# A change to a kernel

A Trainium2 kernel in Tile for eight cores. Each change is traced through the code before it is run; then its result is given, and at the end why.

## The inputs

From the reference program:

~~~python
kernel_name = 'mk_flamingo_gated_d1_seqx_r4_7792cc'
~~~

The reference program's inputs, by name, type and shape, before any split over the cores:

~~~text
x: bfloat16 [16, 128, 1024]
ctx_4096: bfloat16 [16, 128, 1024]
g_xattn: bfloat16 [1]
g_ffn: bfloat16 [1]
L0_xattn_Wq: bfloat16 [1024, 1024]
L0_xattn_Wk: bfloat16 [1024, 256]
L0_xattn_Wv: bfloat16 [1024, 256]
L0_xattn_Wo: bfloat16 [1024, 1024]
L0_ffn_W_gate: bfloat16 [2752, 1024]
L0_ffn_W_up: bfloat16 [2752, 1024]
L0_ffn_W_down: bfloat16 [1024, 2752]
~~~

## The kernel

This version passes the check below.

~~~python
from contextlib import ExitStack
from concourse import bass, mybir
from concourse.libnrt import (
    PhysicalAddress,
    get_dma_mask_from_physical,
    logical_to_physical_core_id,
)
BF = mybir.dt.bfloat16
F32 = mybir.dt.float32
AF = mybir.ActivationFunctionType
ALU = mybir.AluOpType
AX = mybir.AxisListType
ET = mybir.EngineType
GROUPS = [list(range(8))]
ALL8 = ("core_a", "core_b", "hbm")
FS = 344
ROWS = [128, 128, 88]
ORDER = [(b, hq, p) for hq in range(2) for b in range(2) for p in range(2)]
N_ARMS = 512
ORDER_OF_WORK = """
pm1 Q1a A1 A0 pm0 Q2a pm2 Q1b Q2b R1 B1 A2 R0 Qc1a Q3a Qc2a B0 Q3b C0 R2 m0 X0 A3 m1 Q0a Q0b
Qc3a B2 f02 f06 e0 C1 X1 R3 Qc0a A6 B3 V0a V0b f00 m2 f03 e1 A5 R6 C2 X2 m3 f05 Vc0 D0 D1 V1a R5
C3 e2 A4 X3 r0 r1 E0 B5 V1b E1 T00 R4 e3 C5 m5 X5 A7 f01 t00a f13 Vc1 B4 B6 D2 W000 f04 e5 C4
f07 R7 m6 m4 X4 D3 B7 W001 C6 r2 E2 e4 C7 X6 D4 r3 E3 D5 f17 m7 X7 T10 f12 e6 W010 r4 r5 E4 e7
E5 T01 D6 t10v D7 W011 f11 f15 t01a W002 W003 W012 f16 r6 f14 r7 E7 E6 T11 W013 x00 W110 W111
W100 W101 y00 t11a W102 W103 W112 x01 y01 g0 f10 s0 a0 Y01 Y00 S5 W113 x10 z01v S4 z00a G0 G3 G2
y10 x11 y11 g1 s1 a1 Y10 S5cv Y11 G1 S4cv z10a z11v
"""
EPS = 1e-5
LAST = [(0, 0, [512]), (0, 512, [512]), (1, 0, [256]), (1, 256, [256]), (1, 512, [256]), (1, 768, [128, 128])]
def input_shard_spec():
    return {
        "x": (ALL8, None, None),
        "ctx_4096": (ALL8, None, None),
        "L0_ffn_W_gate": (ALL8, None),
        "L0_ffn_W_up": (ALL8, None),
        "L0_ffn_W_down": (ALL8, None),
    }
def kernel(tc, ins, outs):
    nc = tc.nc
    x, ctx = ins["x"], ins["ctx_4096"]
    wq, wk, wv, wo = (ins["L0_xattn_W" + c] for c in "qkvo")
    wg, wu, wd = (ins["L0_ffn_W_" + c] for c in ("gate", "up", "down"))
    out = outs[0]
    with (
        tc.sbuf_pool(name="big", bufs=1) as big,
        tc.sbuf_pool(name="small", bufs=1) as small,
        tc.sbuf_pool(name="rot", bufs=2) as rot,
        ExitStack() as stack,
    ):
        body(tc, nc, stack, big, small, rot, x, ctx, wq, wk, wv, wo, wg, wu, wd,
             ins["g_xattn"], ins["g_ffn"], out)
def body(tc, nc, stack, big, small, rot, x, ctx, wq, wk, wv, wo, wg, wu, wd, g1, g2, out):
    pe, dve, act, pool, sp = nc.tensor, nc.vector, nc.scalar, nc.gpsimd, nc.sync
    def at(shape, off, name, dt=BF):
        return big.tile(shape, dt, name=name, offset=off)
    OW = [0, 32768, 65536]
    ctx_s = at([128, 2, 1024], 69632, "ctx_s")
    ctxT = at([128, 8, 256], 73728, "ctxT")
    xn = at([128, 2, 1024], 77824, "xn")
    xnT = at([128, 8, 256], 81920, "xnT")
    wk_s = at([128, 8, 256], 88064, "wk_s")
    wv_s = at([128, 8, 256], 92160, "wv_s")
    wq_r = at([128, 8, 1024], 49152, "wq_r")
    wq_s = at([128, 8, 2, 4, 4, 32], 96256, "wq_s")
    wo_s = at([128, 8, 1024], 112640, "wo_s")
    ngu = [at([128, 2, -(-n // 32), 256], 135168 + 4096 * i, f"ngu{i}") for i, n in enumerate(ROWS)]
    ndr = at([128, 8, 88], 150528, "ndr")
    sgu = [at([128, 16 * n], 151936 + 4096 * i, f"sgu{i}") for i, n in enumerate(ROWS)]
    sd = at([128, 22, 128], 163456, "sd")
    x_s = at([128, 2, 1024], 169088, "x_s")
    qT = at([128, 2, 2, 4, 128], 173184, "qT")
    kT = at([128, 2, 256], 177280, "kT")
    V = at([128, 2, 8, 34], 178304, "V")
    x1 = at([128, 2, 1024], 187648, "x1", F32)
    act.preload_act_table_set("natural_log_exp_and_others")
    gb = small.tile([128, 2], BF, name="gb")
    act.dma_start(out=gb[:, 0:1], in_=g1[None, :].to_broadcast([128, 1]))
    act.dma_start(out=gb[:, 1:2], in_=g2[None, :].to_broadcast([128, 1]))
    for b in range(2):
        sp.dma_start(out=x_s[:, b, :], in_=x[b])
    for b in range(2):
        sp.dma_start(out=ctx_s[:, b, :], in_=ctx[b])
    sp.dma_start(out=wk_s[:], in_=wk[:, :].rearrange("(k p) n -> p k n", p=128))
    wqv = wq[:, :].rearrange("(k p) n -> p k n", p=128)
    for i, ks in ((0, slice(0, 4)), (0, slice(4, 8)), (1, slice(0, 8))):
        sp.dma_start(out=wq_r[:, ks, i * 512:(i + 1) * 512], in_=wqv[:, ks, i * 512:(i + 1) * 512])
    sp.dma_start(out=wv_s[:], in_=wv[:, :].rearrange("(k p) n -> p k n", p=128))
    def blocks(i):
        if i < 2:
            return [(64 * c + 32 * i, 32 * c) for c in range(4)]
        return [(256, 0), (288, 32), (312, 56)]
    def load_share(i):
        for j, src in enumerate((wg, wu)):
            for c, (row, _) in enumerate(blocks(i)):
                sp.dma_start(out=ngu[i][:, j, c, :],
                             in_=src[row:row + 32, :].rearrange("f (q e) -> q f e", q=4))
    load_share(0)
    wdv = wd[:, :].rearrange("d (r f) -> d r f", f=FS)
    sp.dma_start(out=ndr[:], in_=wdv[:, :, 256:344])
    wov = wo[:, :].rearrange("(k p) n -> p k n", p=128)
    for ks in (slice(0, 4), slice(4, 8)):
        sp.dma_start(out=wo_s[:, ks, :], in_=wov[:, ks, :])
    load_share(1)
    load_share(2)
    ident = small.tile([128, 128], BF, name="ident")
    pool.memset(ident[:], 0.0)
    pool.affine_select(out=ident[:], in_=ident[:], compare_op=ALU.not_equal, fill=1.0,
                       base=0, pattern=[[-1, 128]], channel_multiplier=1)
    eps = small.tile([128, 1], F32, name="eps")
    dve.memset(eps[:], EPS)
    dve.memset(V[:, :, :, 32:33], 1.0)
    mbuf = [small.tile([128, 4, 32], BF, name=f"mbuf{u}") for u in range(8)]
    for u in range(8):
        (pool if u > 1 else dve).memset(mbuf[u][:], 0.0)
    N = {}
    def stats(src, b, i, tag):
        if ("st", tag, b) not in N:
            N["st", tag, b] = rot.tile([128, 2, 6], F32, name="st" + tag)
        dve.bn_stats(out=N["st", tag, b][:, i, :], in_=src[:, b, i * 512:(i + 1) * 512])
    def aggr(b, tag):
        mv = N["mv", tag, b] = rot.tile([128, 2], F32, name="mv" + tag)
        dve.bn_aggr(out=mv[:], in_=N["st", tag, b][:].rearrange("p a c -> p (a c)"))
    def rstd(b, tag):
        mv = N["mv", tag, b]
        rs = N["rs", tag, b] = rot.tile([128, 1], F32, name="rs" + tag)
        act.activation(out=rs[:], in_=mv[:, 1:2], func=AF.Ln, bias=eps[:])
        act.activation(out=rs[:], in_=rs[:], func=AF.Exp, scale=-0.5)
    def apply(src, dst, b, tag):
        dve.tensor_scalar(out=dst[:, b, :], in0=src[:, b, :], scalar1=N["mv", tag, b][:, 0:1],
                          scalar2=N["rs", tag, b][:], op0=ALU.subtract, op1=ALU.mult)
    def half_transposed(src, dst, b, c, copy):
        t = pt([128, 4, 128], BF)
        for k in range(4 * c, 4 * c + 4):
            cols = (src[:, b, :].rearrange("p (d k) -> p k d", k=8)[:, k, :] if src is x2n
                    else src[:, b, k * 128:(k + 1) * 128])
            pe.transpose(t[:, k % 4, :], cols, ident[:])
        copy(out=dst[:, 4 * c:4 * c + 4, b * 128:(b + 1) * 128], in_=t[:])
    def transposed(src, dst, b, copies=(dve.tensor_copy, act.copy)):
        for c, copy in enumerate(copies):
            half_transposed(src, dst, b, c, copy)
    attn = at([128, 2, 1024], 199936, "attn")
    attnT = at([128, 8, 256], 69632, "attnT")
    x2n = at([128, 2, 1024], 88064, "x2n")
    x2nT = at([128, 8, 256], 195840, "x2nT")
    tg = small.tile([128, 2], F32, name="tg")
    WGU = [at([128, 8, 2, 8, n], OW[i], f"WGU{i}") for i, n in enumerate(ROWS)]
    WD = [at([128, 8, 11, 128], (88064, 112640)[i], f"WD{i}") for i in range(2)]
    pp = stack.enter_context(tc.psum_pool(name="pp", bufs=3))
    pw = stack.enter_context(tc.psum_pool(name="pw", bufs=1))
    early = tc.psum_pool(name="early", bufs=4)
    pools = [early.__enter__()]
    def pt(shape, dt=F32):
        return pools[-1].tile(shape, dt, name="p")
    idle = small.tile([128, 512], BF, name="idle")
    dve.memset(idle[:], 0.0)
    def warm(n, t=None):
        t = t or pt([128, 512])
        for _ in range(n):
            pe.matmul(t[:], lhsT=idle[:, 0:128], rhs=idle[:], start=True, stop=True)
    with tc.manual_schedule(engines={ET.PE, ET.DVE, ET.Activation}):
        warm(8)
        sel = small.tile([128, 4, 128], BF, name="sel")
        sel1 = small.tile([128, 4], F32, name="sel1")
        dve.tensor_reduce(out=sel1[:], in_=ident[:].rearrange("p (h r) -> p r h", h=4)[:, 0:4, :],
                          axis=AX.X, op=ALU.add)
        dve.tensor_copy(out=sel[:], in_=sel1[:].unsqueeze(2).to_broadcast([128, 4, 128]))
        def k_proj(hq):
            t = pt([128, 256])
            for k in range(8):
                pe.matmul(t[:], lhsT=wk_s[:, k, hq * 128:(hq + 1) * 128], rhs=ctxT[:, k, :],
                          start=k == 0, stop=k == 7)
            act.copy(out=kT[:, hq, :], in_=t[:])
        def v_proj(b, hq):
            t = pt([128, 128])
            for k in range(8):
                pe.matmul(t[:], lhsT=ctxT[:, k, b * 128:(b + 1) * 128], rhs=wv_s[:, k, hq * 128:(hq + 1) * 128],
                          start=k == 0, stop=k == 7)
            act.copy(out=V[:, b, 4 * hq:4 * hq + 4, 0:32], in_=t[:].rearrange("p (h d) -> p h d", d=32))
        for b in range(2):
            stats(x_s, b, 0, "a")
            stats(x_s, b, 1, "a")
            if b:
                transposed(ctx_s, ctxT, 0)
            aggr(b, "a")
            rstd(b, "a")
        apply(x_s, xn, 0, "a")
        gf = small.tile([128, 2], F32, name="gf")
        dve.tensor_scalar(out=gf[:], in0=gb[:], scalar1=20.0, scalar2=-20.0, op0=ALU.min, op1=ALU.max)
        act.activation(out=gf[:], in_=gf[:], func=AF.Exp, scale=2.0)
        transposed(ctx_s, ctxT, 1)
        apply(x_s, xn, 1, "a")
        transposed(xn, xnT, 0)
        dve.tensor_scalar(out=gf[:], in0=gf[:], scalar1=1.0, scalar2=None, op0=ALU.add)
        dve.reciprocal(out=gf[:], in_=gf[:])
        dve.tensor_scalar(out=tg[:], in0=gf[:], scalar1=-2.0, scalar2=1.0, op0=ALU.mult, op1=ALU.add)
        k_proj(0)
        transposed(xn, xnT, 1)
        k_proj(1)
        def q_permute(hq, ks, gs=range(4)):
            src = wq_r[:, ks, hq * 512:(hq + 1) * 512].rearrange(
                "p k (h g d) -> p k h g d", h=4, g=4)
            for g in gs:
                (dve if g < 2 else pool).tensor_copy(
                    out=wq_s[:, ks, hq, g, :, :], in_=src[:, :, :, g, :])
        def q_proj(hq, g):
            t = pt([128, 256])
            for k in range(8):
                pe.matmul(t[:], lhsT=wq_s[:, k, hq, g, :, :].rearrange("p h d -> p (h d)"),
                          rhs=xnT[:, k, :], start=k == 0, stop=k == 7)
                if k == 3:
                    yield
            (act.copy if g % 2 or hq else dve.tensor_copy)(
                out=qT[:, hq, :, g, :], in_=t[:].rearrange("p (b q) -> p b q", b=2))
            yield
        def flip_gu(i, j, only=None):
            n = ROWS[i]
            rows = sgu[i][:, 0:16 * n].rearrange("p (j k f) -> p j k f", j=2, k=8)
            src = ngu[i][:, j].rearrange("p c (d k) -> p c k d", k=8)
            for c, (_, f) in enumerate(blocks(i)):
                if only in (None, c):
                    dve.transpose(out=rows[:, j, :, f:f + 32], in_=src[:, c, :, :])
        def load_d():
            view = wd[:, :].rearrange("(a c) (r f) -> a c r f", c=4, f=FS)
            for q in range(4):
                sp.dma_start(out=ndm[32 * q:32 * q + 32], in_=view[:, :, :, 64 * q:64 * q + 64])
        def flip_d(i, c):
            dve.transpose(out=sd[:, 8 * i:8 * i + 8, :].rearrange("p r (a c) -> p c r a", c=4)[:, c],
                          in_=ndm[:, c, :, 32 * i:32 * i + 32])
        def spread(qs):
            t = pt([128, 128 * len(qs)], BF)
            for n, q in enumerate(qs):
                c = (q - 16) * 128 if q < 21 else 576
                pe.transpose(t[:, n * 128:(n + 1) * 128],
                             ndr[:].rearrange("p r f -> p (r f)")[:, c:c + 128], ident[:])
            copy = (yield) or act.copy
            copy(out=sd[:, qs[0]:qs[-1] + 1, :], in_=t[:].rearrange("p (n c) -> p n c", c=128))
            yield
        def send_gu(*pieces):
            send([(WGU[i][:].rearrange("p r j k f -> p r (j k f)"), sgu[i][:, 0:16 * ROWS[i]])
                  for i in pieces])
        def send(pairs):
            views = [(d, s_) for d, s_ in pairs]
            with tc.collective(replica_groups=GROUPS, shared_outs=[d for d, _ in views],
                               sems=len(views)) as cc:
                incs = [cc.remote_dma_broadcast_einops(d, s_, remote_sem=cc.sems[n],
                                                       repeat="R p c -> S p R c")
                        for n, (d, s_) in enumerate(views)]
                for n, (d, _) in enumerate(views):
                    cc.wait_inc(cc.sems[n], incs[n], acquire=[d])
        def gate_up(t, lhs, cols):
            for gu in range(2):
                for k in range(8):
                    pe.matmul(t[:, gu, cols], lhsT=lhs(gu, k),
                              rhs=x2nT[:, k, cols], start=k == 0, stop=k == 7)
        def piece(i, q):
            return lambda gu, k: WGU[i][:, q, gu, k, :]
        ps_pool = tc.psum_pool(name="ps", bufs=2)
        if True:
            U = {}
            def parts(u):
                b, hq, p = ORDER[u]
                hs = [2 * p, 2 * p + 1]
                return b, hq, p, hs, [slice(32 * h, 32 * h + 32) for h in hs]
            def A(u):
                b, hq, p, hs, prs = parts(u)
                s = ps.tile([128, 2, 512], F32, name="s")
                for g in range(4):
                    for i, pr in enumerate(prs):
                        pe.matmul(s[:, i, g * 128:(g + 1) * 128], lhsT=qT[pr, hq, b, g, :],
                                  rhs=kT[pr, hq, b * 128:(b + 1) * 128],
                                  start=True, stop=True, tile_position=(pr.start, 0))
                U[u, "s"] = s
            def R(u):
                b, hq, p, hs, prs = parts(u)
                s = U[u, "s"]
                dve.tensor_reduce(out=mbuf[u][:, hs[0]:hs[0] + 2, 0:4],
                                  in_=s[:].rearrange("p h (g k) -> p h g k", g=4),
                                  axis=AX.X, op=ALU.max, negate=True)
            def B(u):
                mt = pt([128, 128], BF)
                pe.transpose(mt[:], mbuf[u][:].rearrange("p a c -> p (a c)"), ident[:])
                U[u, "mt"] = mt
            def m(u):
                mt = U[u, "mt"]
                mT = rot.tile([128, 128], BF, name="mT")
                act.copy(out=mT[:], in_=mt[:])
                U[u, "m"] = mT
            def C(u):
                b, hq, p, hs, prs = parts(u)
                st_ = U[u, "st"] = ps.tile([128, 2, 512], F32, name="s")
                for i, pr in enumerate(prs):
                    pe.matmul(st_[:, i, :], lhsT=kT[pr, hq, b * 128:(b + 1) * 128],
                              rhs=qT[pr, hq, b, :, :].rearrange("p g q -> p (g q)"),
                              start=True, stop=False, tile_position=(pr.start, 0))
            def X(u):
                b, hq, p, hs, prs = parts(u)
                mT, st_ = U[u, "m"], U[u, "st"]
                for g in range(4):
                    for i, pr in enumerate(prs):
                        pe.matmul(st_[:, i, g * 128:(g + 1) * 128], lhsT=sel[pr, g, :],
                                  rhs=mT[pr, :], start=False, stop=g == 3,
                                  tile_position=(pr.start, 0))
            def e(u):
                st_ = U[u, "st"]
                P = at([128, 2, 4, 128], 179392 + 2048 * (u % 4), f"P{u}")
                act.activation(out=P[:].rearrange("p h g q -> p h (g q)"), in_=st_[:],
                               func=AF.Exp, scale=32.0 ** -0.5)
                U[u, "P"] = P
            def O(u):
                if (u, "o") not in U:
                    U[u, "o"] = pt([128, 512])
                return U[u, "o"][:, 0:264].rearrange("p (e d) -> p e d", d=33)
            def D(u):
                b, hq, p, hs, prs = parts(u)
                P = U[u, "P"]
                o = O(u)
                for e in range(8):
                    pe.matmul(o[:, e, :], lhsT=P[:, e // 4, e % 4, :],
                              rhs=V[:, b, hq * 4 + hs[e // 4], 0:33], start=True, stop=True)
            def r(u):
                o = O(u)
                rc = U[u, "rc"] = rot.tile([128, 8], F32, name="rc")
                dve.reciprocal(out=rc[:], in_=o[:, :, 32])
            def E(u):
                b, hq, p, hs, prs = parts(u)
                o, rc = O(u), U[u, "rc"]
                c0 = hq * 512 + p * 256
                dve.tensor_tensor(
                    out=attn[:, b, c0:c0 + 256].rearrange("p (e d) -> p e d", d=32),
                    in0=o[:, :, 0:32], in1=rc[:].unsqueeze(2).to_broadcast([128, 8, 32]),
                    op=ALU.mult)
            def wo_tile(b, f):
                if b == f:
                    return pw.tile([128, 512], F32, name="w")[:]
                return ps.tile([128, 2, 512], F32, name="s")[:, 0, :]
            def W(b, f, n):
                if n == 0:
                    U[b, f, "w"] = wo_tile(b, f)
                for k in (2 * n, 2 * n + 1):
                    pe.matmul(U[b, f, "w"], lhsT=attnT[:, k, b * 128:(b + 1) * 128],
                              rhs=wo_s[:, k, f * 512:(f + 1) * 512], start=k == 0, stop=k == 7)
            def x(b, f):
                sl = slice(f * 512, (f + 1) * 512)
                dve.scalar_tensor_tensor(out=x1[:, b, sl], in0=U[b, f, "w"], scalar=tg[:, 0:1],
                                         in1=x_s[:, b, sl], op0=ALU.mult, op1=ALU.add)
            def V_(b, n):
                if n == 0:
                    U[b, "v"] = pt([128, 256])
                for k in range(4 * n, 4 * n + 4):
                    pe.matmul(U[b, "v"][:], lhsT=ctxT[:, k, b * 128:(b + 1) * 128], rhs=wv_s[:, k, :],
                              start=k == 0, stop=k == 7)
            def Vc(b):
                act.copy(out=V[:, b, :, 0:32], in_=U[b, "v"][:].rearrange("p (h d) -> p h d", d=32))
            def Q(g, n):
                if n == 0:
                    U[g, "q"] = pt([128, 256])
                for k in range(4 * n, 4 * n + 4):
                    pe.matmul(U[g, "q"][:], lhsT=wq_s[:, k, 1, g, :, :].rearrange("p h d -> p (h d)"),
                              rhs=xnT[:, k, :], start=k == 0, stop=k == 7)
            def Qc(g, copy):
                copy(out=qT[:, 1, :, g, :], in_=U[g, "q"][:].rearrange("p (b q) -> p b q", b=2))
            def T(src, dst, b, c):
                t = U[b, c, "t"] = pt([128, 4, 128], BF)
                for k in range(4 * c, 4 * c + 4):
                    cols = (src[:, b, :].rearrange("p (d k) -> p k d", k=8)[:, k, :] if src is x2n
                            else src[:, b, k * 128:(k + 1) * 128])
                    pe.transpose(t[:, k % 4, :], cols, ident[:])
            def tc_(dst, b, c, copy):
                copy(out=dst[:, 4 * c:4 * c + 4, b * 128:(b + 1) * 128], in_=U[b, c, "t"][:])
            def run(steps):
                for f in steps:
                    next(f)
            q0 = [q_proj(0, g) for g in range(4)]
            q_permute(0, slice(0, 4))
            run([q0[0], q0[1], q0[2]])
            q_permute(0, slice(4, 8))
            run([q0[0], q0[1], q0[2]])
            run([q0[3], q0[3]])
            early.__exit__(None, None, None)
            pools.append(pp)
            ps = ps_pool.__enter__()
            left = {0: 8, 1: 8}
            def flip(i, k):
                flip_gu(i, k // 4, k % 4)
                left[i] -= 1
                if not left[i]:
                    send_gu(i)
            S = {4: spread([16, 17, 18, 19]), 5: spread([20, 21])}
            first, pf = [], None
            engine = {"a": act.copy, "v": dve.tensor_copy}
            for op in ORDER_OF_WORK.split():
                c, arg = op[0], op[1:]
                if op in ("pm1", "pm2"):
                    q_permute(1, slice(0, 4) if op == "pm1" else slice(4, 8), (1,))
                elif op == "pm0":
                    q_permute(1, slice(0, 8), (0, 2, 3))
                elif c in "ARBmCXeDrE":
                    {"A": A, "R": R, "B": B, "m": m, "C": C, "X": X, "e": e, "D": D, "r": r, "E": E}[c](int(arg))
                elif op[:2] == "Vc":
                    Vc(int(op[2]))
                elif c == "V":
                    V_(int(op[1]), "ab".index(op[2]))
                elif op[:2] == "Qc":
                    Qc(int(op[2]), engine[op[3]])
                elif c == "Q":
                    Q(int(op[1]), "ab".index(op[2]))
                elif c in "TY":
                    T(*((attn, attnT) if c == "T" else (x2n, x2nT)), int(op[1]), int(op[2]))
                elif c in "tz":
                    tc_(attnT if c == "t" else x2nT, int(op[1]), int(op[2]), engine[op[3]])
                elif c == "W":
                    W(*map(int, arg))
                elif c == "x":
                    x(*map(int, arg))
                elif c == "y":
                    stats(x1, int(op[1]), int(op[2]), "b")
                elif c == "g":
                    aggr(int(arg), "b")
                elif c == "s":
                    rstd(int(arg), "b")
                elif c == "a":
                    apply(x1, x2n, int(arg), "b")
                elif c == "f":
                    flip(*map(int, arg))
                elif c == "S":
                    if len(op) == 2:
                        next(S[int(op[1])])
                    else:
                        S[int(op[1])].send(engine[op[3]])
                elif c == "G":
                    if pf is None:
                        ps_pool.__exit__(None, None, None)
                        pf = stack.enter_context(tc.psum_pool(name="pf", bufs=4))
                    first.append(pf.tile([128, 2, 256], F32, name="f"))
                    gate_up(first[-1], piece(0, len(first) - 1), slice(0, 128))
        hT = at([128, 22, 256], 173184, "hT")
        pool.memset(hT[0:64, 21, :], 0.0)
        def swish(t, j):
            gs = rot.tile([128, 256], BF, name="gs", bufs=3)
            act.activation(out=gs[:], in_=t[:, 0, :], func=AF.Silu)
            dve.tensor_tensor(out=hT[:, j, :], in0=gs[:], in1=t[:, 1, :], op=ALU.mult)
        for q in range(4):
            gate_up(first[q], piece(0, q), slice(128, 256))
            swish(first[q], q)
            if q < 2:
                flip_gu(2, q)
        send_gu(2)
        WH = at([128, 8, 1408], 137216, "WH")
        def gather_rest(gu, ks):
            src = WGU[2][:, :, gu, ks, :].rearrange("p r k f -> p k r f")
            dve.tensor_copy(out=WH[:, ks, 640 * gu:640 * gu + 616].rearrange("p k (r f) -> p k r f", f=88),
                            in_=src[:, :, 0:7, :])
            dve.tensor_copy(out=WH[:, ks, 640 * gu + 616:640 * gu + 640], in_=src[:, :, 7, 0:24])
            dve.tensor_copy(out=WH[:, ks, 1280 + 64 * gu:1344 + 64 * gu], in_=src[:, :, 7, 24:88])
        ndm = at([128, 4, 8, 64], 151936, "ndm")
        load_d()
        for i in range(2):
            for q in range(0 if i else 4, 8):
                t = pf.tile([128, 2, 256], F32, name="f")
                gate_up(t, piece(i, q), slice(0, 256))
                swish(t, 8 * i + q)
                if i == 1 and q < 4:
                    flip_d(q // 2, 2 * q % 4)
                    flip_d(q // 2, 2 * q % 4 + 1)
                    if q == 3:
                        send([(WD[h][:].rearrange("p r j w -> p r (j w)"),
                               sd[:, 11 * h:11 * h + 11, :].rearrange("p j w -> p (j w)")) for h in range(2)])
                if i == 1 and 3 <= q < 7:
                    for gu in range(2):
                        gather_rest(gu, slice(2 * q - 6, 2 * q - 4))
        for q in range(5):
            t = pf.tile([128, 2, 256], F32, name="f")
            gate_up(t, lambda gu, k: WH[:, k, 640 * gu + 128 * q:640 * gu + 128 * q + 128], slice(0, 256))
            swish(t, 16 + q)
        t = pf.tile([128, 256], F32, name="f")
        for k in range(8):
            pe.matmul(t[:], lhsT=WH[:, k, 1280:1408], rhs=x2nT[:, k, :], start=k == 0, stop=k == 7)
        gs = rot.tile([128, 256], BF, name="gs", bufs=3)
        act.activation(out=gs[64:128, :], in_=t[0:64, :], func=AF.Silu)
        dve.tensor_tensor(out=hT[64:128, 21, :], in0=gs[64:128, :], in1=t[64:128, :], op=ALU.mult)
    outv = out[:, :, :].rearrange("(r b) p d -> b p r d", b=2)
    off, rv, ys = 0, [], []
    for n, (b, c0, widths) in enumerate(LAST):
        w = sum(widths)
        rv.append(at([128, 8, w], 16 * off, f"rv{n}"))
        ys.append(at([128, w], 169088 + 2 * off, f"y{n}"))
        off += w
    with tc.collective(replica_groups=GROUPS, shared_outs=[r[:] for r in rv],
                       sems=sum(len(ws) for _, _, ws in LAST)) as cc:
        sems = iter(cc.sems)
        for n, (b, c0, widths) in enumerate(LAST):
            lo, used = 0, []
            for w in widths:
                cols = slice(lo, lo + w)
                t = pt([128, w])
                c = c0 + lo
                for j in range(22):
                    pe.matmul(t[:], lhsT=hT[:, j, b * 128:(b + 1) * 128],
                              rhs=WD[j // 11][:, c // 128:(c + w) // 128, j % 11, :],
                              start=j == 0, stop=j == 21)
                dve.scalar_tensor_tensor(out=ys[n][:, cols], in0=t[:], scalar=tg[:, 1:2],
                                         in1=x1[:, b, c:c + w], op0=ALU.mult, op1=ALU.add)
                used.append(next(sems))
                lo += w
                store = outv[b][:, :, c0:c0 + lo] if lo == sum(widths) else None
                gather(tc, nc, cc, used, ys[n], rv[n], cols, store)
def lanes(arm, rank):
    base = arm.logical - arm.logical % 8
    src, to = (logical_to_physical_core_id(base + r, arm.node_id_4, trn_type="TRN2")
               for r in (rank, 0))
    return PhysicalAddress.from_phys(to), get_dma_mask_from_physical(src, to)
def gather(tc, nc, cc, sems, y, rv, cols, store):
    for arm in tc.SwitchCoreId([ET.Pool, ET.SP], n=N_ARMS):
        rank = arm.logical % 8
        if rank:
            pa, mask = lanes(arm, rank)
            cc.remote_dma(rv[:, rank, cols], y[:, cols], remote_sem=sems[-1], pid=pa.pnc,
                          routing_id=pa.rid, dma_engine_mask=mask)
        elif store is not None:
            cc.wait_entry_barrier(synchronizes=[rv[:]])
            nc.sync.dma_start(out=store[:, 0, :], in_=y[:])
            total = sum(lanes(arm, r)[1].bit_count() for r in range(1, 8))
            for sem in sems:
                cc.wait_inc(sem, total, acquire=[rv[:]])
            nc.sync.dma_start(out=store[:, 1:8, :], in_=rv[:, 1:8, :])
~~~

## The check

Each version is built for the chip and then run in the instruction-level simulator with its race detector on. The run must end, and the outputs must be finite and agree with the reference within bounds. A version can fail by a data race, a semaphore race, a deadlock, NaN or inf, wrong values, a read of memory that it has not written, or a refusal by the build. The simulator fills memory that was never written with NaN and refuses most reads of bytes that still belong to an earlier tile. Tile gives a tile its slot at its first write; tiles of one tag take their slots in the order in which the code first writes them, while other ready work may be reordered; a deadlock over slots is found when the kernel is built.

## Change 1, to the kernel above

~~~diff
--- before.py
+++ after.py
@@ -18,13 +18,13 @@
 ORDER = [(b, hq, p) for hq in range(2) for b in range(2) for p in range(2)]
 N_ARMS = 512
 ORDER_OF_WORK = """
-pm1 Q1a A1 A0 pm0 Q2a pm2 Q1b Q2b R1 B1 A2 R0 Qc1a Q3a Qc2a B0 Q3b C0 R2 m0 X0 A3 m1 Q0a Q0b
-Qc3a B2 f02 f06 e0 C1 X1 R3 Qc0a A6 B3 V0a V0b f00 m2 f03 e1 A5 R6 C2 X2 m3 f05 Vc0 D0 D1 V1a R5
-C3 e2 A4 X3 r0 r1 E0 B5 V1b E1 T00 R4 e3 C5 m5 X5 A7 f01 t00a f13 Vc1 B4 B6 D2 W000 f04 e5 C4
-f07 R7 m6 m4 X4 D3 B7 W001 C6 r2 E2 e4 C7 X6 D4 r3 E3 D5 f17 m7 X7 T10 f12 e6 W010 r4 r5 E4 e7
-E5 T01 D6 t10v D7 W011 f11 f15 t01a W002 W003 W012 f16 r6 f14 r7 E7 E6 T11 W013 x00 W110 W111
-W100 W101 y00 t11a W102 W103 W112 x01 y01 g0 f10 s0 a0 Y01 Y00 S5 W113 x10 z01v S4 z00a G0 G3 G2
-y10 x11 y11 g1 s1 a1 Y10 S5cv Y11 G1 S4cv z10a z11v
+pm1 Q1a A0 A1 pm0 pm2 Q1b Q0a Q0b R0 B0 A2 Qc1a Q2a R1 m0 Qc0a B1 Q2b C0 X0 R2 A3 B2 Qc2a Q3a
+Q3b f06 f00 e0 C1 R3 m1 X1 f03 Qc3a A5 V1a V1b f05 e1 A4 R5 A7 m2 B5 B3 f02 Vc1 V0a V0b R4 m5 B4
+C3 m3 X3 R7 Vc0 D0 D1 C4 m4 X4 e3 C5 X5 B7 f01 r0 r1 E0 E1 T00 S5 e4 A6 f13 f04 f07 m7 D4 e5
+t00v W000 D5 C2 X2 R6 S5ca B6 W001 r4 r5 E4 D3 e2 E5 T01 C7 C6 X7 f12 f10 m6 X6 D2 f16 t01a W002
+W003 f17 r3 e7 f15 E3 D7 W010 r2 e6 E2 T10 D6 W011 W012 W013 x00 r7 f11 t10a E7 r6 f14 E6 T11
+W100 W110 W101 y00 x01 t11a W102 W103 W111 W112 y01 g0 s0 a0 Y00 Y01 W113 S4 x10 y10 z00a z01v
+G2 G0 G3 x11 y11 g1 s1 S4ca a1 Y10 Y11 G1 z10v z11a
 """
 EPS = 1e-5
 LAST = [(0, 0, [512]), (0, 512, [512]), (1, 0, [256]), (1, 256, [256]), (1, 512, [256]), (1, 768, [128, 128])]
@@ -283,7 +283,7 @@
                 U[u, "mt"] = mt
             def m(u):
                 mt = U[u, "mt"]
-                mT = rot.tile([128, 128], BF, name="mT")
+                mT = rot.tile([128, 128], BF, name="mT", bufs=4)
                 act.copy(out=mT[:], in_=mt[:])
                 U[u, "m"] = mT
             def C(u):
@@ -320,7 +320,7 @@
                               rhs=V[:, b, hq * 4 + hs[e // 4], 0:33], start=True, stop=True)
             def r(u):
                 o = O(u)
-                rc = U[u, "rc"] = rot.tile([128, 8], F32, name="rc")
+                rc = U[u, "rc"] = rot.tile([128, 8], F32, name="rc", bufs=4)
                 dve.reciprocal(out=rc[:], in_=o[:, :, 32])
             def E(u):
                 b, hq, p, hs, prs = parts(u)
~~~

### Trace

1. Inventory, in diff order.
 - Hunk 1 rewrites `ORDER_OF_WORK`: the PE, DVE and ACT program order over tags "s" (`ps`, 2 slots of two banks), "p" (`pp`, 3 slots) and "w" (1 slot), and over the offset tiles `P0..P7`, `attn`, `attnT`, `x2n`, `sd`, `sgu0/1`.
 - Hunk 2 gives tag "mT" `bufs=4` (was 2).
 - Hunk 3 gives tag "rc" `bufs=4` (was 2).

2. Tokens and parser. Each of A, R, B, m, C, X, e, D, r, E appears for u=0..7. `f0x` is 06 00 03 05 02 01 04 07 and `f1x` is 13 12 10 16 17 15 11 14. Both make eight, so `left[i]` reaches 0 once each and both `send_gu(i)` run. `S5ca` and `S4ca` have length 4, so `engine[op[3]]` is `act.copy`. Each follows its `next`, so the generator is suspended at `(yield)` and accepts the send. All 16 W tokens are present, and G appears four times.

3. Query and mask inputs. `Q1a` follows `pm1` and `Q1b` follows `pm2`. `Q0a`, `Q2a` and `Q3a` follow `pm0`. The first hq=1 score is `A5`, and `Qc1a Qc0a Qc2a Qc3a` all precede it. Each B follows its R (`R5 A7 m2 B5`, `R3 ... B3`, `R4 m5 B4`, `R7 ... B7`, `R6 S5ca B6`). Each m follows its B, and each X follows its m and C.

4. Does tag "s" ever need a third slot? First writes: A0, A1; A2 after R0; C0 after R1; A3 after R2; C1 after e0; A5 after R3; A4 after e1; A7 after R5; C3 after R4; C4 after R7; C5 after e3; A6 after e4; C2 after e5; C7 after R6; C6 after e2; W010 after e7; W100 after e6. Every freeing reader is earlier in the program and at most two tiles are live, so no slot wait points forward.

5. Tag "p", three slots. Q1, Q0, B0 fill it. Then Q2 after Qc1a, B1 after Qc0a, B2 after m0, Q3 after Qc2a, V1 after m1, B5 after m2, B3 after Qc3a, V0 after Vc1, B4 after m5, D0 after m3, D1 after Vc0, B7 after m4. Next T00 after E0, S5 after E1, D4 after m7, D5 after t00v, B6 after S5ca, D3 after E4, T01 after E5, D2 after m6, D7 after E3, T10 after t01a, D6 after E2. At the end T11 follows E7, Y00 follows t10a, Y01 follows E6, S4 follows t11a, Y10 follows z00a, Y11 follows z01v. All of them look backwards.

6. Tag "w": W000 takes it, and `x00` reads it before `W110` reuses it.

7. Tag "mT". Write order is m0 m1 m2 m5 m3 m4 m7 m6. X2 comes late, so m2 stays live across m5, m3, m4 and m7. At m3 the live tiles are m2, m5, m3; at m4, after X3, they are m2, m5, m4. The old two slots would not hold this; four do. Would m7 be forced onto m2's slot? A strict rotation would do that, and X2 needs C2, which needs e5, which follows m7 on ACT: a cycle. But slots come from a free pool, and X3, X4 and X5 precede m7, so three slots are free. m2's slot is not required. At m6 X2 is already past. The printed lines show no rotation rule.

8. Tag "rc": r0 r1 | r4 r5 | r3 r2 | r7 r6, never more than two live. Four slots suffice under either policy.

9. Space. The offset tiles end at 199936+4096 = 204032. `small`: 32 (gb) + 256 + 32 + 2048 + 32 (tg) + 1024 (idle) + 1024 (sel) + 32 + 32 (gf) = 4512. `rot` after the change: st 64·2·2 = 256, mv 128, rs 128, mT 1024, rc 128, gs 1536, together 3200. The sum is 211744. The Trainium skill's SBUF page leaves about 208 KiB after descriptor scratch, so about 1 KiB remains.

10. `P` aliasing at `179392 + 2048 * (u % 4)`. e order is 0 1 3 4 5 2 7 6. e4 overwrites P0: D0 is earlier. e5 overwrites P1: D1 is earlier. e7 overwrites P3: `E4 D3` sits before it. e6 overwrites P2: `X6 D2` sits before it. Each D follows its e. D0, D1, D4 and D5 follow `Vc0`; D3, D2, D7 and D6 follow `Vc1`. No read of a replaced tile arises.

11. Attention transposes. T00 needs E0 and E1, T01 needs E4 and E5, T10 needs E3 and E2, T11 needs E7 and E6; all precede. `t00v` precedes W000, `t01a` precedes W002 and W012, `t10a` precedes W100 and W110, `t11a` precedes W102 and W112. `attnT` covers only the bytes of `ctx_s`, whose last transpose is before the loop, so the later `ctxT` reads by V1 and V0 are untouched. The shared key `U[b, c, "t"]` is overwritten by each Y only after the matching t copy.

12. Normalisation. x00, y00, x01, y01, g0, s0, a0, Y00 run in dependency order, and so do x10, y10, x11, y11, g1, s1, a1, Y10. `S4ca` between s1 and a1 only writes `sd[16:20]`, outside the `flip_d` ranges 0..15. x10 and x11 follow W103 and W113.

13. Closing `ps_pool` at the first G. The remaining "s" tiles are (0,1), read by x01, and (1,0), read by `x10`. Both precede `G2`. `pf` then takes four one-bank slots for four G tiles. `z00a z01v` precede G2, so `x2nT` columns 0..127 are written. A G's digit is unused, since `len(first) - 1` picks the piece. x11 reads the "w" bank in another pool.

14. PSUM banks and row tiles. In A, C and X each `i` writes its own bank (`[128, 2, 512]` fp32 is two banks), with one row position per bank. Reuse by another row pair follows a reader on DVE or ACT. C7 and C6 are open together in separate slots, so `start=True` in one clears no bits of the other.

15. Collectives. `send_gu(1)` lands on `WGU1`, which covers `wq_r`. The last `wq_r` reads are pm0 and pm2, near the start. `WGU2` is still sent after the loop. Semaphore counts are unchanged.

16. Weighing. No fault was found: each data and slot dependency points backwards in program order. The riskiest access is the `mT` write of m7 while m2 is still unread; `bufs=4` with X3, X4 and X5 already past closes it, given free-pool slots. The space margin of about 1 KiB is second. The forecast is a pass.

Verdict before the run: it passes the check (chance of passing: 84 in 100).

### Result

The version passed the check.

## Why change 1 passed

A near version deadlocked:

~~~text
concourse.bass_interp.DeadlockException: Deadlock detected!
Tile mT_554 (needed by I-555, InstTensorCopy from kernel.py::287) is waiting for a slot of tag 'mT' (without tag= or offset=, a tile's tag is its name) of pool 'rot' (bufs=2); all of that tag's slots are held by mT_529, mT_547.
Tile ndm_1046 (needed by I-1047, InstDMACopy from kernel.py::226) is waiting for a slot of tag 'offset=151936 bytes=4096 bufs=1 align_bytes=32' of pool 'big' (bufs=1); all of that tag's slots are held by sgu0_116.
If the tiles on a line above must be live at the same time, raise bufs= for their tag or give some of them another tag.
[cut]
~~~

From that version to this one:

~~~diff
--- before.py
+++ after.py
@@ -284,5 +284,5 @@
             def m(u):
                 mt = U[u, "mt"]
-                mT = rot.tile([128, 128], BF, name="mT")
+                mT = rot.tile([128, 128], BF, name="mT", bufs=4)
                 act.copy(out=mT[:], in_=mt[:])
                 U[u, "m"] = mT
@@ -321,5 +321,5 @@
             def r(u):
                 o = O(u)
-                rc = U[u, "rc"] = rot.tile([128, 8], F32, name="rc")
+                rc = U[u, "rc"] = rot.tile([128, 8], F32, name="rc", bufs=4)
                 dve.reciprocal(out=rc[:], in_=o[:, :, 32])
             def E(u):
~~~

The new order delays `X2`, the last reader of m2's `mT`, until `C2 X2`, after `e5` and `D5`. The ACT copies meanwhile run `m2`, `m5`, `m3`, `m4`, `m7`. At `m3` three tiles must be live (m2, m5, m3), and at `m4` again three (m2, m5, m4).

The near version kept two slots, and its message says so: `mT_554` waits at the `mT` copy while `mT_529` and `mT_547` hold both. Likely these are m3, m2 and m5. On PE, `X3` stands before both `X5` and `X2`, so neither holder can be released before `m3` is written. That closes the cycle. The second message line, `ndm_1046` waiting for `sgu0_116`, is likely downstream of the same stall.

`rot.tile([128, 128], BF, name="mT", bufs=4)` gives one slot more than the peak of three. The `rc` edit is not what cures it: its order is r0 r1, r4 r5, r3, r2, r7, r6, with at most two live.

The deciding rule comes from the message and the code: a tile first written while its tag's slots are all held waits, and under `manual_schedule` each listed engine (here PE, DVE and Activation) keeps the written order.

On a chip. No chip run of this version is shown, and a pass in the simulator leaves that open.

The trace in hindsight. The forecast was right. Step 7 decided it: it counted m2, m5, m3 at `m3` and m2, m5, m4 at `m4`, said that two slots "would not hold this", and the near version's message confirms it. Recounted, `m7` finds only m2 live of four slots. Its cycle under strict rotation is sound too, because PE must pass `D5`, which reads what `e5` wrote, before `C2`.

Step 7 rested on an unprinted point, slots taken from a free pool. The pass agrees with that reading. Step 8 rightly found `rc` never above two. Step 9's sum holds: 204032 + 4512 + 3200 = 211744, leaving about 1 KiB, and the build settles that doubt.

To carry over. When a manual schedule delays a reader of a rotating tile, count the live tiles of that tag at each later first write, and check whether any holder's last reader stands behind the waiting tile's own reader on the same engine.
